# A change to a kernel

A Trainium2 kernel in raw Bass. Each change is traced through the code before it is run; then its result is given, and at the end why.

## The inputs

From the reference program:

~~~python
kernel_name = 'mk_perceiver_d2_seqx_r8_e46d29'
~~~

The reference program's inputs, by name, type and shape:

~~~text
x: float32 [64, 32, 128]
ctx_1024: float32 [64, 257, 128]
mask_Bx1x1xS2_fk0: float32 [64, 1, 1, 257]
mask_BxS2_bk0: bool [64, 257]
L0_xattn_Wq: float32 [128, 128]
L0_xattn_bq: float32 [128]
L0_xattn_Wk: float32 [128, 128]
L0_xattn_bk: float32 [128]
L0_xattn_Wv: float32 [128, 128]
L0_xattn_bv: float32 [128]
L0_xattn_Wo: float32 [128, 128]
L0_xattn_bo: float32 [128]
L0_attn_Wq: float32 [128, 128]
L0_attn_Wk: float32 [128, 64]
L0_attn_Wv: float32 [128, 64]
L0_attn_memory: float32 [64, 64]
L0_attn_memory_norm: float32 [64]
L0_attn_memory_weight: float32 [1]
L0_ffn_router_w: float32 [128, 8]
L0_ffn_router_b: float32 [8]
L0_ffn_w1: float32 [8, 128, 512]
L0_ffn_b1: float32 [8, 512]
L0_ffn_w2: float32 [8, 512, 128]
L0_ffn_b2: float32 [8, 128]
L1_xattn_Wq: float32 [128, 1024]
L1_xattn_Wkv: float32 [128, 2048]
L1_xattn_Wout: float32 [1024, 128]
L1_xattn_bout: float32 [128]
L1_xattn_g_media: float32 [128]
L1_xattn_b_media: float32 [128]
L1_xattn_g_latent: float32 [128]
L1_xattn_b_latent: float32 [128]
L1_attn_dw_w: float32 [128, 1, 4]
L1_attn_dw_b: float32 [128]
L1_attn_pw_w: float32 [128, 128]
L1_attn_pw_b: float32 [128]
L1_attn_ln1_g: float32 [128]
L1_attn_ln1_b: float32 [128]
L1_attn_f_w: float32 [384, 128]
L1_attn_f_b: float32 [384]
L1_attn_dp_w: float32 [128, 192]
L1_attn_ln2_g: float32 [128]
L1_attn_ln2_b: float32 [128]
L1_attn_mlp_w1: float32 [512, 128]
L1_attn_mlp_b1: float32 [512]
L1_attn_mlp_w2: float32 [128, 512]
L1_attn_mlp_b2: float32 [128]
L1_attn_ln3_g: float32 [128]
L1_attn_ln3_b: float32 [128]
L1_ffn_w_gate: float32 [512, 128]
L1_ffn_w_up: float32 [512, 128]
L1_ffn_w_down: float32 [128, 512]
~~~

## The kernel

This version passes the check below. Parts that the changes do not touch are left out, as marked.

~~~python
import concourse.bass as bass
from concourse import mybir
from contextlib import ExitStack
F32 = mybir.dt.float32
I32 = mybir.dt.int32
BF16 = mybir.dt.bfloat16
ALU = mybir.AluOpType
ACT = mybir.ActivationFunctionType
AXX = mybir.AxisListType.X
BATCH, LAT, D, CTX = 64, 32, 128, 257
TOK = BATCH * LAT
HEADS = 16
CHUNK = 512
NCH = TOK // CHUNK
TILES = TOK // 128
EPS = 1e-5
LOWEST = -3.3895313892515355e38
class Core:
    def __init__(self, nc, ctx):
        self.nc, self.ctx = nc, ctx
        self.bank = ctx.enter_context(nc.psum_tensor("bank", [128, 8, CHUNK], F32))
        self.xT = self.sb("xT", [128, TOK])
        self.yT = self.sb("yT", [128, TOK])
        self.ident = self.sb("ident", [128, 128])
# ... lines 25 to 31 left out
    def sb(self, name, shape, dt=F32, ctx=None):
        return (ctx or self.ctx).enter_context(self.nc.sbuf_tensor(name, shape, dt))
    def sem(self, name):
        return self.ctx.enter_context(self.nc.semaphore(name))
# ... lines 36 to 51 left out
        def sb(prefix, shapes, dt=F32):
            return {n: core.sb(f"{prefix}_{n}", shape, dt) for n, shape in shapes.items()}
# ... lines 54 to 121 left out
def layernorm(core, name, src, dst, gamma=None, beta=None, twice=False, room=None, fetch=None):
    nc = core.nc
    mean, var = core.bank[:, 0:4, :], core.bank[:, 4:8, :]
    with ExitStack() as own:
        sq, rstd = room or [core.sb(f"{name}_{n}", [128, TOK], ctx=own) for n in ("sq", "rstd")]
        mean_ready, centred, squared, var_ready, log_ready, rstd_ready, scaled = core.norm_sems
        before = core.norms * NCH
        core.norms += 1
        spent, spent_sems = core.spent, core.spent_sems
        core.spent, core.spent_sems = ExitStack(), []
# ... lines 132 to 161 left out
        def _(act):
            nc.scalar.preload_act_table_set("natural_log_exp_and_others")
            for s in range(NCH + 1):
# ... lines 165 to 167 left out
                if s >= 1:
                    act.wait_ge(var_ready, before + s)
                    nc.scalar.activation(chunk(rstd, s - 1), var[:, s - 1, :], ACT.Ln, bias=(core.eps_twice if twice else core.eps)[:, 0:1],
                                         scale=1.0 + EPS if twice else 1.0).then_inc(log_ready, 1)
                    act.wait_ge(log_ready, before + s)
                    nc.scalar.activation(chunk(rstd, s - 1), chunk(rstd, s - 1), ACT.Exp, scale=-0.5).then_inc(rstd_ready, 1)
def cross_attention_0(core, t):
    nc = core.nc
    DH, GROUPS, RING = D // HEADS, 4, 4
    QUADS = BATCH // RING
    layernorm(core, "ln0", core.xT, core.yT)
    with ExitStack() as own:
        sb = lambda n, s, dt=F32: core.sb(n, s, dt, own)
        sem = core.stage_sem
        w = core.weights
        wq, wk, wv, wo, bias, bv = (w.a[n] for n in ("wq", "wk", "wv", "wo", "bias", "bv"))
        qT, oT = sb("a_qT", [128, TOK]), sb("a_oT", [128, TOK])
        own_head = sb("a_own_head", [128, 4])
        vl, vlast = sb("a_vl", [BATCH, 128]), sb("a_vlast", [128, BATCH, GROUPS, DH])
        ctT, low = sb("a_ctT", [128, RING, CTX]), sb("a_low", [128, RING, CTX])
        kT, qb = sb("a_kT", [128, 2, CTX]), sb("a_qb", [128, 2, 4, LAT])
        v = sb("a_v", [128, 2, 2, 4, GROUPS, DH + 1])
        P, nmax = sb("a_p", [128, 2, GROUPS, CTX]), sb("a_nmax", [128, 2, GROUPS])
        pT = sb("a_pT", [128, 2, 2, GROUPS, 4, LAT])
        edge = sb("a_edge", [128, 2, GROUPS, DH + 1])
        osum, orecip = sb("a_osum", [128, GROUPS, DH + 1]), sb("a_orecip", [128, GROUPS])
        orow = sb("a_orow", [128, BATCH, GROUPS, DH])
        S = [core.bank[:, g, 0:CTX] for g in range(GROUPS)]
        TP = [core.bank[:, 4 + k, :] for k in range(2)]
        KP, VP = core.bank[:, 6, 0:CTX], core.bank[:, 7, 0:256]
        OP = core.bank[:, 7, 256:256 + GROUPS * (DH + 1)].rearrange("p (g d) -> p g d", g=GROUPS)
        q_made, q_copied, head_step, vl_made, vl_copied = (sem(f"a_{n}") for n in ("q_made", "q_copied", "head_step", "vl_made", "vl_copied"))
        vl_stored, vl_loaded, ones_made = sem("a_vl_stored"), sem("a_vl_loaded"), sem("a_ones_made")
        ct_loaded, low_loaded = ([sem(f"a_{n}_loaded{r}") for r in range(RING)] for n in ("ct", "low"))
        qb_made, k_made, k_copied, v_made, v_copied = (sem(f"a_{n}") for n in ("qb_made", "k_made", "k_copied", "v_made", "v_copied"))
        s_made, masked, exp_made, edge_made = (sem(f"a_{n}") for n in ("s_made", "masked", "exp_made", "edge_made"))
        t_made, t_copied, o_made, o_kept = (sem(f"a_{n}") for n in ("t_made", "t_copied", "o_made", "o_kept"))
        inverted, scaled, turned, out_made = (sem(f"a_{n}") for n in ("inverted", "scaled", "turned", "out_made"))
# ... lines 206 to 234 left out
        with nc.Block() as block:
# ... lines 236 to 267 left out
            def _(pool):
                def queries(i, r, first=False):
# ... lines 270 to 275 left out
                def edges(i, r, first):
# ... lines 277 to 280 left out
                    probs = P[:, r % 2, :, CTX - 1:CTX]
# ... lines 282 to 287 left out
                def body(i, first, last):
                    for r in range(RING):
                        edges(i, r, first)
                        if not (last and r >= 2):
                            queries(i, r + 2)
                peeled(pool, QUADS, body)
            @block.tensor
            def _(pe):
                def keys(i, r, first=False):
# ... lines 297 to 301 left out
                def values(i, r, first=False):
                    n = i * RING + r
                    if not first:
                        pe.wait_ge(o_kept, n - 1)
                    for k in range(2):
                        ins = nc.tensor.matmul(VP[:, 128 * k:128 * k + 128], ctT[:, r % RING, 128 * k:128 * k + 128], wv[:], start=True, stop=True)
                    ins.then_inc(v_made, 1)
                def scores(i, r, first=False):
                    n = i * RING + r
                    pe.wait_ge(k_copied, n + 1)
                    pe.wait_ge(qb_made, n + 1)
                    if not first:
                        pe.wait_ge(masked, n * GROUPS)
                    for g in range(GROUPS):
                        rows = slice(32 * g, 32 * g + 32)
                        nc.tensor.matmul(S[g], qb[rows, r % 2].rearrange("p h q -> p (h q)"), kT[rows, r % 2, :], start=True, stop=True).then_inc(s_made, 1)
                def transposes(i, r, first=False):
                    n = i * RING + r
                    pe.wait_ge(exp_made, (n + 1) * GROUPS)
                    if not first:
                        pe.wait_ge(t_copied, n * 2)
                    for k in range(2):
                        for g in range(GROUPS):
                            ins = nc.tensor.transpose(TP[k][:, 128 * g:128 * g + 128], P[:, r % 2, g, 128 * k:128 * k + 128], core.ident[:])
                        ins.then_inc(t_made, 1)
                def output(i, r, last=False):
                    n = i * RING + r
                    pe.wait_ge(t_copied, (n + 1) * 2)
                    pe.wait_ge(v_copied, n + (1 if last else 2))
                    if last:
                        pe.wait_ge(o_kept, n)
                    for g in range(GROUPS):
                        for k in range(2):
                            for h in range(4):
                                ins = nc.tensor.matmul(OP[32 * h:32 * h + 32, g, :], pT[:, r % 2, k, g, h, :], v[:, r % 2, k, h, g, :],
                                                       start=(k == 0), stop=(k == 1))
                    ins.then_inc(o_made, 1)
                def body(i, first, last):
                    for r in range(RING):
                        if not (last and r == RING - 1):
                            scores(i, r + 1)
                        if not (first and r == 0):
                            output(i, r - 1)
                        if not (last and r >= RING - 2):
                            keys(i, r + 2)
                        transposes(i, r, first and r == 0)
                        if not (last and r == RING - 1):
                            values(i, r + 1, first and r == 0)
# ... lines 350 to 356 left out
            def _(act):
                def exponential(i, r, g):
                    n = i * RING + r
                    act.wait_ge(masked, n * GROUPS + (g + 1))
                    nc.scalar.activation(P[:, r % 2, g, :], P[:, r % 2, g, :], ACT.Exp, bias=nmax[:, r % 2, g:g + 1], scale=-1.0).then_inc(exp_made, 1)
                def transposed(i, r, k, first):
                    n = i * RING + r
                    act.wait_ge(t_made, n * 2 + (k + 1))
                    if not (first and r < 2):
                        act.wait_ge(o_made, n - 1)
                    nc.scalar.activation(pT[:, r % 2, k].rearrange("p g h q -> p (g h q)"), TP[k], ACT.Copy).then_inc(t_copied, 1)
                def body(i, first, last):
                    for r in range(RING):
                        ahead = not (last and r == RING - 1)
                        if ahead:
                            for g in range(2):
                                exponential(i, r + 1, g)
                        for k in range(2):
                            transposed(i, r, k, first)
                        if ahead:
                            for g in range(2, GROUPS):
                                exponential(i, r + 1, g)
                for g in range(GROUPS):
                    exponential(0, 0, g)
                peeled(act, QUADS, body)
            @block.vector
            def _(dve):
                def mask(i, r, first=False):
                    n = i * RING + r
                    dve.wait_ge(low_loaded[r % RING], (i + r // RING) * 16 + 16)
                    if not first:
                        dve.wait_ge(t_made, (n - 1) * 2)
                        dve.wait_ge(edge_made, n - 1)
                    for g in range(GROUPS):
                        dve.wait_ge(s_made, n * GROUPS + (g + 1))
                        nc.vector.nop(nofuse=True)
                        nc.vector.tensor_tensor_reduce(P[:, r % 2, g, :], S[g], low[:, r % RING, :], -1.0, 3.4e38, ALU.add, ALU.min,
                                                       accum_out=nmax[:, r % 2, g:g + 1]).then_inc(masked, 1)
                def keys(i, r, first=False):
                    n = i * RING + r
                    dve.wait_ge(k_made, n + 1)
                    if not first:
                        dve.wait_ge(s_made, (n - 1) * GROUPS)
                    nc.vector.tensor_scalar(kT[:, r % 2, :], KP, bias[:, 1:2], None, ALU.add).then_inc(k_copied, 1)
                def values(i, r, first=False):
                    n = i * RING + r
                    dve.wait_ge(v_made, n + 1)
                    if not first:
                        dve.wait_ge(o_made, n - 1)
                    nc.vector.tensor_tensor(v[:, r % 2, :, :, :, 0:DH].rearrange("p k h g d -> p k (h g) d"), VP.rearrange("p (k h d) -> p k h d", k=2, d=DH),
                                            bv[:].rearrange("p (h d) -> p h d", d=DH).unsqueeze(1).broadcast_to([128, 2, HEADS, DH]), ALU.add).then_inc(v_copied, 1)
                def add_edge(i, r, last=False):
                    n = i * RING + r
                    if last:
                        dve.wait_ge(scaled, n)
                    dve.wait_ge(edge_made, n + 1)
                    dve.wait_ge(o_made, n + 1)
                    nc.vector.tensor_tensor(osum[:], OP, edge[:, r % 2], ALU.add).then_inc(o_kept, 1)
                def divide(i, r):
                    n = i * RING + r
                    dve.wait_ge(o_kept, n + 1)
                    nc.vector.reciprocal(orecip[:], osum[:, :, DH]).then_inc(inverted, 1)
                    dve.wait_ge(inverted, n + 1)
                    nc.vector.tensor_tensor(orow[:, bass.ds(n, 1)].rearrange("p a g d -> p (a g) d"), osum[:, :, 0:DH], orecip[:].unsqueeze(2).broadcast_to([128, GROUPS, DH]), ALU.mult).then_inc(scaled, 1)
                def body(i, first, last):
                    for r in range(RING):
                        if not (last and r == RING - 1):
# ... lines 424 to 426 left out
                        if not (last and r >= RING - 2):
                            keys(i, r + 2)
                        if not (first and r == 0):
                            divide(i, r - 1)
                        if not (last and r == RING - 1):
                            values(i, r + 1, first and r == 0)
                keys(0, 0, True)
                keys(0, 1, True)
                dve.wait_ge(ones_made, 1)
                values(0, 0, True)
                mask(0, 0, True)
                peeled(dve, QUADS, body)
                add_edge(QUADS, -1, True)
                divide(QUADS, -1)
        with nc.Block() as block:
            @block.vector
            def _(dve):
                for c in range(NCH):
                    nc.vector.transpose(chunk(oT, c), chunk(orow[:].rearrange("p b g d -> p (b g d)"), c)).then_inc(turned, 1)
                for c in range(NCH):
                    dve.wait_ge(out_made, c + 1)
                    nc.vector.scalar_tensor_tensor(chunk(core.xT, c), core.bank[:, c, :], bias[:, 3:4], chunk(core.xT, c),
                                                   ALU.add, ALU.add)
            @block.tensor
            def _(pe):
                for c in range(NCH):
                    pe.wait_ge(turned, c + 1)
                    nc.tensor.matmul(core.bank[:, c, :], wo[:], chunk(oT, c), start=True, stop=True).then_inc(out_made, 1)
def memory_attention_0(core, t):
    nc = core.nc
    DH, KV = 8, 64
    GROUPS = BATCH // 4
    layernorm(core, "ln1", core.xT, core.yT)
    with ExitStack() as own:
        sb = lambda n, s, dt=F32: core.sb(n, s, dt, own)
        sem = core.sem
        wq, wk, wv, mem, norm_col, gate = (core.weights.b[n] for n in ("wq", "wk", "wv", "mem", "norm_col", "gate"))
        w_loaded = core.weights.b_loaded
        norm = sb("b_norm", [128, 2])
# ... lines 466 to 472 stand in the diff
            @block.gpsimd
            def _(pool):
                step = 0
                def select(m, base, pattern, by):
                    nonlocal step
                    pool.wait_ge(mask_step, step)
                    nc.gpsimd.affine_select(out=m, in_=m, compare_op=ALU.is_ge, fill=0.0, base=base, pattern=pattern,
                                            channel_multiplier=by).then_inc(mask_step, 1)
# ... lines 481 to 487 stand in the diff
                                        pattern=[[-2, TILES], [-1, 2], [0, KV]], channel_multiplier=1).then_inc(mask_step, 1)
                step += 1
                for g in range(4):
# ... lines 491 to 498 stand in the diff
                for n, w in enumerate((wq, wk)):
                    for c in range(NCH):
                        nc.tensor.matmul(core.bank[:, n * NCH + c, :], w[:], chunk(core.yT, c), start=True, stop=True).then_inc(q_made, 1)
            @block.vector
            def _(dve):
                nc.vector.memset(norm[:], 0.0).then_inc(gate_step, 1)
                nc.vector.memset(gate[:, 1:2], 0.0).then_inc(gate_step, 1)
                dve.wait_ge(w_loaded, 128)
                dve.wait_ge(gate_step, 2)
                for r in range(2):
                    rows = slice(KV * r, KV * r + KV)
                    nc.vector.tensor_copy(norm[rows, r:r + 1], norm_col[rows, :])
                for n, dst in enumerate((qT, kT)):
                    for c in range(NCH):
                        dve.wait_ge(q_made, n * NCH + c + 1)
                        nc.vector.tensor_copy(chunk(dst, c), core.bank[:, n * NCH + c, :]).then_inc(q_copied, 1)
# ... lines 515 to 517 left out
                nc.vector.reciprocal(gate[:, 2:3], gate[:, 2:3]).then_inc(gate_step, 1)
                dve.wait_ge(gate_step, 5)
                nc.vector.tensor_scalar(gate[:, 3:4], gate[:, 2:3], -1.0, 1.0, ALU.mult, ALU.add)
            @block.scalar
            def _(act):
                act.wait_ge(w_loaded, 128)
                act.wait_ge(gate_step, 2)
                nc.scalar.activation(gate[:, 1:2], gate[:, 0:1], ACT.Exp, scale=-1.0).then_inc(gate_step, 1)
        with ExitStack() as loop:
            sb = lambda n, s, dt=F32: core.sb(n, s, dt, loop)
# ... lines 528 to 547 stand in the diff
            block = loop.enter_context(nc.Block())
            def due(n, delay):
                c, rest = divmod(n - delay, STEP)
                return c if rest == 0 and 0 <= c < NCH else None
            @block.gpsimd
            def _(pool):
                def body(i, first, last):
                    for j in range(2):
                        n = i * 2 + j
                        if not first:
                            pool.wait_ge(s_made, n - 1)
# ... lines 559 to 612 stand in the diff
                            ins = nc.tensor.matmul(DEN[:, 2 * m:2 * m + 2], high[:, 512 * c + 128 * m:512 * c + 128 * m + 128], norm[:], start=True, stop=True)
                        ins.then_inc(num_made, 1)
                    c = due(n, 3)
# ... lines 616 to 683 stand in the diff
                        act.wait_ge(elu_made, c + 1)
                        nc.scalar.activation(chunk(low, c), NUM, ACT.Copy).then_inc(num_kept, 1)
                    c = due(n, 4)
                    if c is not None:
                        act.wait_ge(turned, c + 1)
# ... lines 689 to 741 stand in the diff
                        nc.vector.tensor_scalar(chunk(low, c), chunk(qT, c), 0.0, None, ALU.min).then_inc(clipped, 1)
                    c = due(n, 1)
                    if c is not None:
# ... lines 745 to 757 stand in the diff
                        nc.vector.tensor_tensor(chunk(low, c), chunk(low, c), SPREAD, ALU.mult).then_inc(weighed, 1)
# ... lines 759 to 785 stand in the diff
    def __init__(self, core, own):
        sb = lambda n, s, dt=F32: core.sb(n, s, dt, own)
        self.keyT = sb("x_keyT", [128, BATCH, CTX + LAT])
        self.affine = sb("x_affine", [128, 5])
        self.media, self.blank = sb("x_media", [128, 2, 128]), sb("x_blank", [128, 128])
        self.blank_made, self.blank_stored = core.sem("x_blank_made"), core.sem("x_blank_stored")
        self.wqk, self.wvo = sb("x_wqk", [128, HEADS, 128]), sb("x_wvo", [128, HEADS, 128])
        self.mask8, self.low = sb("x_mask8", [BATCH, CTX + LAT], mybir.dt.uint8), sb("x_low", [BATCH, CTX + LAT])
        self.low_dram = core.nc.dram_tensor("mask1_low", (BATCH, CTX + LAT), F32, kind="Internal").ap()
# ... lines 795 to 803 left out
def experts_0(core, t, cx):
    nc = core.nc
    E, HID, KCH, CHOICES = 8, 512, 4, 2
# ... lines 807 to 812 left out
    HEAD = 64
    BIG, BELOW_HALF = 1.5 * 2.0 ** 23, -255.0 / 512
    with ExitStack() as own:
        sb = lambda n, s, dt=F32: core.sb(n, s, dt, own)
# ... lines 817 to 833 left out
        taken = 44 * (CTX + LAT)
# ... lines 835 to 847 left out
        best, top, pick = (scratch(TILES) for _ in range(3))
        chosen, weighed = scratch(CHOICES * TILES, E), scratch(CHOICES * TILES, E)
        whole, parts128, ones, before = (scratch(128) for _ in range(4))
# ... lines 851 to 857 left out
        assert taken <= BATCH * (CTX + LAT)
        at_row = core.yT[:].bitcast(BF16).rearrange("p (n r) -> p n r", r=128)
        wide = lambda v: v.unsqueeze(2).broadcast_to([128, TILES, E])
# ... lines 861 to 872 left out
        def fetch(sp):
# ... lines 874 to 877 left out
            sp.dma_start(cx.media[:].rearrange("p n d -> p (n d)"), t["L1_xattn_media"].broadcast_to([128, 256])).then_inc(affine_loaded, 16)
# ... lines 879 to 881 left out
        sem = core.stage_sem
# ... lines 883 to 888 left out
        top_made, exp_made, gates_made, diagonals = (sem(f"c_{n}") for n in ("top_made", "exp_made", "gates_made", "diagonals"))
# ... lines 890 to 893 left out
        measured, summed, logged, rooted, centred, turned, kept = (
# ... lines 895 to 897 left out
        UP, Y, XT, TC = ([core.bank[:, 2 * n + r, :] for r in range(2)] for n in range(4))
# ... lines 899 to 975 left out
        def _(pe):
# ... lines 977 to 1045 left out
            for s in range(SLOTS + 1):
                if s % 4 == 0 and s < SLOTS:
                    _, values = nc.values_load_multi_w_load_instructions(weight_at[0:1, s:s + 4], engines=(mybir.EngineType.PE,), min_val=0, max_val=(E - 1) * WIDTH)
# ... lines 1049 to 1067 left out
        def _(act):
            def keep_product(n):
                dst, scale = ((cx.wqk, HEAD ** -0.5), (cx.wvo, 1.0))[n]
# ... lines 1071 to 1094 left out
            def keep_keys(u):
                act.wait_ge(turned, u + 1)
                if u == LAST:
                    keys, src = cx.keyT[:, :, CTX + LAT - 1], TC[u % 2][:, 0:BATCH]
                else:
                    keys = cx.keyT[:, 4 * (u // 2):4 * (u // 2) + 4, 128 * (u % 2):128 * (u % 2) + 128].rearrange("p b (r k) -> p b r k", r=4)
# ... lines 1101 to 1123 left out
        def _(dve):
# ... lines 1125 to 1151 left out
            def normalise(u):
                rows, tiles = rows_of(u)
                at = slot_of(u)
                dve.wait_ge(rooted, u + 1)
                for m in range(tiles):
                    ins = v.tensor_scalar(ct[0:rows, at, m, :], ct[0:rows, at, m, :], moments[0:rows, at, m, 0:1], rstd[0:rows, at, m:m + 1],
                                          ALU.subtract, ALU.mult)
                ins.then_inc(centred, 1)
# ... lines 1160 to 1223 left out
            def load_places(s):
                _, values = nc.values_load_multi_w_load_instructions(weight_at[0:1, s:s + 4], engines=(mybir.EngineType.DVE,), min_val=0, max_val=(E - 1) * WIDTH)
# ... lines 1226 to 1251 left out
def cross_attention_1(core, t, cx):
    nc = core.nc
    KEYS, BLOCKS = CTX + LAT, 10
    GROUPS = 4
# ... lines 1256 to 1259 left out
        sb = lambda n, s, dt=F32: core.sb(n, s, dt, own)
        sem = core.stage_sem
# ... lines 1262 to 1267 left out
        P, pT = sb("d_p", [128, 2, GROUPS, BLOCKS * 32]), sb("d_pT", [128, 2, GROUPS, BLOCKS * 32])
        nmax, total, rtotal = (sb(f"d_{n}", [128, 2, GROUPS]) for n in ("nmax", "total", "rtotal"))
        a, latent_part = sb("d_a", [128, 2, HEADS, 4, LAT]), sb("d_latent_part", [128, 4, 128])
        S = [core.bank[:, n, 0:KEYS] for n in (0, 1)]
# ... lines 1272 to 1275 left out
        lat_turned, lat_kept, lat_stored = (sem(f"d_lat_{n}") for n in ("turned", "kept", "stored"))
        padded, latents_placed = sem("d_padded"), sem("d_latents_placed")
        q_made, q_copied = sem("d_q_made"), sem("d_q_copied")
        s_made, max_made, exp_made, recip, normed, turned = (sem(f"d_{n}") for n in ("s_made", "max_made", "exp_made", "recip", "normed", "turned"))
        o_made, o_copied, out_made, out_added = (sem(f"d_{n}") for n in ("o_made", "o_copied", "out_made", "out_added"))
# ... lines 1281 to 1318 left out
                def normalise(i, u):
                    b, g = divmod(u, GROUPS)
                    pool.wait_ge(recip, i * UNITS + (u + 1))
                    p = P[:, b % 2, g, 0:KEYS]
                    nc.gpsimd.tensor_tensor(p, p, rtotal[:, b % 2, g:g + 1].broadcast_to([128, KEYS]), ALU.mult).then_inc(normed, 1)
                nc.gpsimd.tensor_copy(keyT[:, :, CTX - 1:EDGE], latT[:].rearrange("p (b q) -> p b q", b=BATCH)).then_inc(latents_placed, 1)
                nc.gpsimd.memset(P[:, :, :, KEYS:BLOCKS * 32], 0.0).then_inc(padded, 1)
                def body(i, first, last):
                    for u in range(UNITS):
                        normalise(i, u)
# ... lines 1329 to 1341 left out
                def scores(i, b, g, first):
                    u = b * GROUPS + g
                    if g == 0 and b % 4 == 0:
                        pe.wait_ge(q_copied, (i * 2 + b // 4) * 4 + 4)
                    if not (first and u < 2):
                        pe.wait_ge(max_made, i * UNITS + (u - 1))
                    nc.tensor.matmul(S[u % 2], q[:, b // 4, b % 4, 4 * g:4 * g + 4, :].rearrange("p h q -> p (h q)"),
                                     keyT[:, bass.ds(i * EIGHT + b, 1), :].rearrange("p a k -> p (a k)"), start=True, stop=True).then_inc(s_made, 1)
# ... lines 1350 to 1407 left out
                def exponential(i, u):
                    b, g = divmod(u, GROUPS)
                    act.wait_ge(max_made, i * UNITS + (u + 1))
                    p = P[:, b % 2, g, 0:KEYS]
                    nc.scalar.activation(p, p, ACT.Exp, bias=nmax[:, b % 2, g:g + 1], scale=-1.0,
                                         accum_out=total[:, b % 2, g:g + 1]).then_inc(exp_made, 1)
# ... lines 1414 to 1419 left out
                def body(i, first, last):
                    for b in range(EIGHT):
                        for g in range(GROUPS):
                            exponential(i, b * GROUPS + g)
                        if not (last and b >= 4):
                            queries(i, b)
                        if not (first and b == 0):
                            latent_means(i, b - 1)
# ... lines 1428 to 1443 left out
                def invert(i, u):
                    b, g = divmod(u, GROUPS)
                    dve.wait_ge(exp_made, i * UNITS + (u + 1))
                    nc.vector.reciprocal(rtotal[:, b % 2, g:g + 1], total[:, b % 2, g:g + 1]).then_inc(recip, 1)
# ... lines 1448 to 1501 left out
    core.spent, core.spent_sems = ExitStack(), []
    with ExitStack() as own:
        own.enter_context(spent)
        sb = lambda n, s, dt=F32: core.sb(n, s, dt, own)
        sem = core.sem
        cols, fb, pw, fw, dpa, dpb, w1, w2 = (core.weights.e[n] for n in ("cols", "fb", "pw", "fw", "dpa", "dpb", "w1", "w2"))
        fneg, fhalf, eps_twice = sb("e_fneg", [128, 4]), sb("e_fhalf", [128, 4]), sb("e_eps_twice", [128, 1])
        hT, taps, conv_bias = sb("e_hT", [128, TOK]), sb("e_taps", [128, K, 128]), sb("e_conv_bias", [128, 1])
        sq, rstd, both = sb("e_sq", [128, TOK]), sb("e_rstd", [128, TOK]), sb("e_both", [128, TOK])
        kept, new, cand, seq = (sb(f"e_{n}", [128, 2, 3, CHUNK]) for n in ("kept", "new", "cand", "seq"))
        mid = sb("e_mid", [128, 2, KCH, CHUNK])
        xT, yT = core.xT, core.yT
# ... lines 1514 to 1523 left out
        up_made, act_made, down_made, summed, finished = (sem(f"e_{n}") for n in ("up_made", "act_made", "down_made", "summed", "finished"))
# ... lines 1525 to 1833 left out
def quantised_ffn_1(core, t, z):
# ... lines 1835 to 1839 left out
    with ExitStack() as own:
        sb = lambda n, s, dt=F32: core.sb(n, s, dt, own)
        sem = core.sem
# ... lines 1843 to 1848 left out
        most, mult, sd = (sb(f"f_{n}", [128, TILES]) for n in ("most", "mult", "sd"))
        Y, X = [core.bank[:, n, :] for n in range(4)], [core.bank[:, n, :] for n in range(4, 8)]
# ... lines 1851 to 1854 left out
        gu_made, silu_made, h_made, most_made, pair_step, mult_made, rounded, clipped, t_made, t_copied, d_made, finished = (
            sem(f"f_{n}") for n in ("gu_made", "silu_made", "h_made", "most_made", "pair_step", "mult_made", "rounded", "clipped", "t_made", "t_copied", "d_made", "finished"))
# ... lines 1857 to 2021 left out
        core = Core(nc, ctx)
        core.weights = Weights(core)
# ... lines 2024 to 2069 left out
    cols = [a[f"L1_attn_{n}"] for n in ("ln1_g", "ln1_b", "ln2_g", "ln2_b", "ln3_g", "ln3_b", "pw_b", "mlp_b2", "dw_b")]
# ... lines 2071 to 2094 left out
~~~

## The check

Each version is built for the chip and then run in the instruction-level simulator with its race detector on. The run must end, and the outputs must be finite and agree with the reference within bounds. A version can fail by a data race, a semaphore race, a deadlock, NaN or inf, wrong values, a read of memory that it has not written, or a refusal by the build. The simulator fills memory that was never written with NaN and refuses most reads of bytes that still belong to an earlier tile.

## Change 1, to the kernel above

~~~diff
--- before.py
+++ after.py
@@ -466,7 +466,7 @@
         place = sb("b_place", [2 * TILES, TILES, 2, KV])
         qT, kT, aT = sb("b_qT", [128, TOK]), sb("b_kT", [128, TOK]), sb("b_aT", [128, TOK])
         own_head = sb("b_own_head", [128, 4])
-        key_scale = sb("b_key_scale", [128, 4])
+        query_scale = sb("b_query_scale", [128, 4])
         gate_step, mask_step = sem("b_gate_step"), sem("b_mask_step")
         q_made, q_copied = sem("b_q_made"), sem("b_q_copied")
         with nc.Block() as block:
@@ -481,7 +481,7 @@
                     step += 1
                 nc.gpsimd.memset(own_head[:], 1.0).then_inc(mask_step, 1)
                 nc.gpsimd.memset(place[:], 0.0).then_inc(mask_step, 1)
-                nc.gpsimd.memset(key_scale[:], DH ** -0.5).then_inc(mask_step, 1)
+                nc.gpsimd.memset(query_scale[:], DH ** -0.5).then_inc(mask_step, 1)
                 step = 3
                 pool.wait_ge(mask_step, step)
                 nc.gpsimd.affine_select(out=place[:], in_=place[:], compare_op=ALU.not_equal, fill=1.0, base=0,
@@ -491,8 +491,8 @@
                     rows = own_head[32 * g:32 * g + 32, :]
                     select(rows, 0, [[-DH, 4]], 1)
                     select(rows, DH - 1, [[DH, 4]], -1)
-                select(key_scale[:], 0, [[-32, 4]], 1)
-                select(key_scale[:], 31, [[32, 4]], -1)
+                select(query_scale[:], 0, [[-32, 4]], 1)
+                select(query_scale[:], 31, [[32, 4]], -1)
             @block.tensor
             def _(pe):
                 pe.wait_ge(w_loaded, 128)
@@ -528,20 +528,21 @@
             qb = sb("b_qb", [128, 2, 4, 4, LAT])
             kb = sb("b_kb", [128, 2, 4, 4, LAT])
             yg = sb("b_yg", [128, 2, 4, 4, LAT])
-            vb = sb("b_vb", [128, 2, 4, 128])
+            v = sb("b_v", [128, 2, 4, 4, DH + 1])
             p = sb("b_p", [128, 2, 4, 4, LAT])
             pT = sb("b_pT", [128, 2, 4, 128])
-            top, total, rtotal = (sb(f"b_{n}", [128, 2, 16]) for n in ("top", "total", "rtotal"))
-            odiag = sb("b_odiag", [128, 2, 4, 4, LAT])
-            S = [core.bank[:, n, :].rearrange("p (c k) -> p c k", k=LAT) for n in (0, 1)]
-            TP, OP, VP = (core.bank[:, n, :].rearrange("p (b k) -> p b k", b=4) for n in (2, 3, 4))
-            qb_made, yg_made, vb_cleared, v_made, v_copied, s_made = (sem(f"b_{n}") for n in ("qb_made", "yg_made", "vb_cleared", "v_made", "v_copied", "s_made"))
-            top_made, shifted, exp_made, summed, recip, normed = (sem(f"b_{n}") for n in ("top_made", "shifted", "exp_made", "summed", "recip", "normed"))
-            t_made, t_copied, o_made, o_masked, o_copied = (sem(f"b_{n}") for n in ("t_made", "t_copied", "o_made", "o_masked", "o_copied"))
+            top, rtotal = sb("b_top", [128, 2, 16]), sb("b_rtotal", [128, 16])
+            orow = sb("b_orow", [128, 16, DH])
+            S = core.bank[:, 0, :].rearrange("p (c k) -> p c k", k=LAT)
+            TP, VP = (core.bank[:, n, :].rearrange("p (b k) -> p b k", b=4) for n in (1, 2))
+            OP = core.bank[:, 4:8, 0:4 * (DH + 1)].rearrange("p h (b d) -> p b h d", b=4)
+            qb_made, yg_made, ones_made, v_made, v_copied, s_made = (sem(f"b_{n}") for n in ("qb_made", "yg_made", "ones_made", "v_made", "v_copied", "s_made"))
+            top_made, shifted, exp_made = (sem(f"b_{n}") for n in ("top_made", "shifted", "exp_made"))
+            t_made, t_copied, o_made, o_inverted, o_scaled, o_turned = (sem(f"b_{n}") for n in ("t_made", "t_copied", "o_made", "o_inverted", "o_scaled", "o_turned"))
             low, high = sb("b_low", [128, TOK]), sb("b_high", [128, TOK])
             inverse, inverse_t = sb("b_inverse", [128, 8]), sb("b_inverse_t", [8, 128])
-            NUM, SPREAD = core.bank[:, 5, :], core.bank[:, 7, :]
-            DEN, TURNED = core.bank[:, 6, 0:8], core.bank[0:8, 6, 128:256]
+            NUM, SPREAD = core.bank[:, 3, :], core.bank[:, 3, :]
+            DEN, TURNED = core.bank[:, 4, 256:264], core.bank[0:8, 5, 256:384]
             clipped, relu_made, expd, elu_made, num_made, num_kept, inverted, turned, turned_kept, spread, weighed, chain = (
                 sem(f"b_{n}") for n in ("clipped", "relu_made", "expd", "elu_made", "num_made", "num_kept", "inverted", "turned", "turned_kept", "spread", "weighed", "chain"))
             STEP = 3
@@ -559,54 +560,61 @@
                         toks = bass.ds(n * 128, 128)
                         queries, keys = (m[:, toks].rearrange("p (b q) -> p b q", b=4) for m in (qT, kT))
                         for g in range(4):
-                            nc.gpsimd.tensor_tensor(kb[:, j, :, g, :], keys, key_scale[:, g:g + 1].unsqueeze(2).broadcast_to([128, 4, LAT]), ALU.mult)
-                            ins = nc.gpsimd.tensor_tensor(qb[:, j, :, g, :], queries, own_head[:, g:g + 1].unsqueeze(2).broadcast_to([128, 4, LAT]), ALU.mult)
+                            nc.gpsimd.tensor_tensor(kb[:, j, :, g, :], keys, own_head[:, g:g + 1].unsqueeze(2).broadcast_to([128, 4, LAT]), ALU.mult)
+                            ins = nc.gpsimd.tensor_tensor(qb[:, j, :, g, :], queries, query_scale[:, g:g + 1].unsqueeze(2).broadcast_to([128, 4, LAT]), ALU.mult)
                         ins.then_inc(qb_made, 1)
-                nc.gpsimd.memset(vb[:], 0.0).then_inc(vb_cleared, 1)
+                nc.gpsimd.memset(v[:], 1.0).then_inc(ones_made, 1)
                 unrolled(GROUPS // 2, body)
             @block.tensor
             def _(pe):
-                def transposes(i, j, first=False):
-                    n = i * 2 + j
-                    pe.wait_ge(normed, n + 1)
-                    if not first:
+                def transposes(n):
+                    pe.wait_ge(exp_made, n + 1)
+                    if n >= 1:
                         pe.wait_ge(t_copied, n)
                     for b in range(4):
-                        ins = nc.tensor.transpose(TP[:, b, :], p[:, j % 2, b].rearrange("p c k -> p (c k)"), core.ident[:])
+                        ins = nc.tensor.transpose(TP[:, b, :], p[:, n % 2, b].rearrange("p c k -> p (c k)"), core.ident[:])
                     ins.then_inc(t_made, 1)
-                def scores(i, j, first):
-                    n = i * 2 + j
+                def scores(n):
+                    j = n % 2
                     pe.wait_ge(qb_made, n + 1)
-                    if not first:
-                        pe.wait_ge(shifted, n - 1)
+                    if n >= 1:
+                        pe.wait_ge(shifted, n)
                     for b in range(4):
-                        ins = nc.tensor.matmul(S[j].rearrange("p (b g) k -> p b (g k)", b=4)[:, b, :], qb[:, j, b].rearrange("p h q -> p (h q)"),
-                                               kb[:, j, b].rearrange("p g k -> p (g k)"), start=True, stop=True)
+                        ins = nc.tensor.matmul(S.rearrange("p (b h) k -> p b (h k)", b=4)[:, b, :], qb[:, j, b].rearrange("p g q -> p (g q)"),
+                                               kb[:, j, b].rearrange("p h k -> p (h k)"), start=True, stop=True)
                     ins.then_inc(s_made, 1)
-                def output(i, j, first=False):
-                    n = i * 2 + j
+                def output(n):
                     pe.wait_ge(t_copied, n + 1)
                     pe.wait_ge(v_copied, n + 1)
-                    if not first:
-                        pe.wait_ge(o_masked, n)
+                    if n >= 1:
+                        pe.wait_ge(o_scaled, n)
+                    c = due(n + 1, 3)
+                    if c is not None:
+                        pe.wait_ge(inverted, c + 1)
+                    c = due(n + 1, 4)
+                    if c is not None:
+                        pe.wait_ge(turned_kept, c + 1)
                     for b in range(4):
-                        ins = nc.tensor.matmul(OP[:, b, :], vb[:, j % 2, b, :], pT[:, j % 2, b, :], start=True, stop=True)
+                        for g in range(4):
+                            for h in range(4):
+                                rows, cols = slice(32 * h, 32 * h + 32), slice(32 * g, 32 * g + 32)
+                                ins = nc.tensor.matmul(OP[cols, b, h, :], pT[rows, n % 2, b, cols], v[rows, n % 2, b, g, :], start=True, stop=True)
                     ins.then_inc(o_made, 1)
-                def values(i, j, first):
-                    n = i * 2 + j
-                    if not (first and j == 0):
+                def values(n):
+                    if n >= 1:
                         pe.wait_ge(v_copied, n)
                     pe.wait_ge(yg_made, n + 1)
                     for b in range(4):
-                        ins = nc.tensor.matmul(VP[:, b, :], yg[:, j, b].rearrange("p r q -> p (r q)"), wv[:], start=True, stop=True)
+                        ins = nc.tensor.matmul(VP[:, b, :], yg[:, n % 2, b].rearrange("p r q -> p (r q)"), wv[:], start=True, stop=True)
                     ins.then_inc(v_made, 1)
-                    retrieve(n)
                 def retrieve(n):
+                    if n >= 1:
+                        pe.wait_ge(o_scaled, n)
                     c = due(n, 2)
                     if c is not None:
                         pe.wait_ge(elu_made, c + 1)
                         if c:
-                            pe.wait_ge(num_kept, c)
+                            pe.wait_ge(weighed, c)
                             pe.wait_ge(turned_kept, c)
                         nc.tensor.matmul(NUM, mem[:], chunk(high, c), start=True, stop=True)
                         for m in range(4):
@@ -616,68 +624,49 @@
                     if c is not None:
                         pe.wait_ge(inverted, c + 1)
                         nc.tensor.transpose(TURNED, inverse[:], core.ident[:]).then_inc(turned, 1)
-                    c = due(n, 5)
+                    c = due(n, 4)
                     if c is not None:
                         pe.wait_ge(turned_kept, c + 1)
-                        if c:
-                            pe.wait_ge(weighed, c)
+                        pe.wait_ge(num_kept, c + 1)
                         for m in range(4):
                             ins = nc.tensor.matmul(SPREAD[:, 128 * m:128 * m + 128], place[0:8, m].rearrange("r s d -> r (s d)"), inverse_t[:], start=True, stop=True)
                         ins.then_inc(spread, 1)
-                def body(i, first, last):
-                    for j in range(2):
-                        if not first:
-                            transposes(i, j - 2)
-                        scores(i, j, first)
-                        if not first:
-                            output(i, j - 2)
-                        values(i, j, first)
-                body(0, True, False)
-                transposes(1, -2, True)
-                scores(1, 0, False)
-                output(1, -2, True)
-                values(1, 0, False)
-                transposes(1, -1)
-                scores(1, 1, False)
-                output(1, -1)
-                values(1, 1, False)
-                for i in range(2, GROUPS // 2):
-                    body(i, False, False)
-                for j in (-2, -1):
-                    transposes(GROUPS // 2, j)
-                    output(GROUPS // 2, j)
+                for n in range(GROUPS):
+                    if n >= 1:
+                        transposes(n - 1)
+                    scores(n)
+                    if n >= 1:
+                        output(n - 1)
+                    values(n)
+                    retrieve(n)
+                transposes(GROUPS - 1)
+                output(GROUPS - 1)
             @block.scalar
             def _(act):
-                def transposed(i, j):
-                    act.wait_ge(t_made, i * 2 + j + 1)
-                    nc.scalar.activation(pT[:, j % 2], TP, ACT.Copy).then_inc(t_copied, 1)
-                def masked(i, j, first=False):
-                    act.wait_ge(o_made, i * 2 + j + 1)
-                    if not first:
-                        act.wait_ge(o_copied, i * 2 + j - 1)
+                def transposed(n):
+                    act.wait_ge(t_made, n + 1)
+                    nc.scalar.activation(pT[:, n % 2], TP, ACT.Copy).then_inc(t_copied, 1)
+                def exponential(n):
+                    act.wait_ge(shifted, n + 1)
+                    nc.scalar.activation(p[:, n % 2], p[:, n % 2], ACT.Exp).then_inc(exp_made, 1)
+                def values(n):
+                    act.wait_ge(v_made, n + 1)
                     for h in range(4):
-                        ins = nc.scalar.activation(odiag[:, j % 2, :, h, :], OP[:, :, 32 * h:32 * h + 32], ACT.Copy, scale=own_head[:, h:h + 1])
-                    ins.then_inc(o_masked, 1)
-                def exponential(i, j):
-                    act.wait_ge(shifted, i * 2 + j + 1)
-                    nc.scalar.activation(p[:, j], p[:, j], ACT.Exp).then_inc(exp_made, 1)
-                def values(i, j):
-                    act.wait_ge(v_made, i * 2 + j + 1)
-                    for g in range(4):
-                        rows = slice(32 * g, 32 * g + 32)
-                        ins = nc.scalar.activation(vb[rows, j, :, rows], VP[rows, :, rows], ACT.Copy)
+                        rows = slice(32 * h, 32 * h + 32)
+                        ins = nc.scalar.activation(v[rows, n % 2, :, :, 0:DH], VP[rows].rearrange("p b (g h d) -> p b g h d", g=4, h=4)[:, :, :, h, :], ACT.Copy)
                     ins.then_inc(v_copied, 1)
-                def tokens(i, j, first=False):
-                    if not first:
-                        act.wait_ge(v_made, i * 2 + j - 1)
-                    feats = core.yT[:, bass.ds((i * 2 + j) * 128, 128)].rearrange("p (b q) -> p b q", b=4)
-                    nc.scalar.activation(yg[:, j], feats.unsqueeze(2).broadcast_to([128, 4, 4, LAT]), ACT.Copy).then_inc(yg_made, 1)
-                def retrieve(n):
+                def tokens(n):
+                    if n >= 2:
+                        act.wait_ge(v_made, n - 1)
+                    feats = core.yT[:, 128 * n:128 * n + 128].rearrange("p (b q) -> p b q", b=4)
+                    nc.scalar.activation(yg[:, n % 2], feats.unsqueeze(2).broadcast_to([128, 4, 4, LAT]), ACT.Copy).then_inc(yg_made, 1)
+                def features(n):
                     c = due(n, 0)
                     if c is not None:
                         nc.scalar.activation(chunk(high, c), chunk(qT, c), ACT.Relu).then_inc(relu_made, 1)
                         act.wait_ge(clipped, c + 1)
                         nc.scalar.activation(chunk(low, c), chunk(low, c), ACT.Exp).then_inc(expd, 1)
+                def retrieve(n):
                     c = due(n, 3)
                     if c is not None:
                         act.wait_ge(num_made, c + 1)
@@ -689,53 +678,42 @@
                         if c:
                             act.wait_ge(spread, c)
                         nc.scalar.activation(inverse_t[:], TURNED, ACT.Copy).then_inc(turned_kept, 1)
-                act.wait_ge(vb_cleared, 1)
-                for j in range(2):
-                    tokens(0, j, True)
-                    exponential(0, j)
-                    values(0, j)
-                    retrieve(j)
-                for j in range(2):
-                    tokens(1, j)
-                    transposed(1, j - 2)
-                    exponential(1, j)
-                    masked(1, j - 2, True)
-                    values(1, j)
-                    retrieve(2 + j)
-                for i in range(2, GROUPS // 2):
-                    for j in range(2):
-                        tokens(i, j)
-                        transposed(i, j - 2)
-                        exponential(i, j)
-                        masked(i, j - 2)
-                        values(i, j)
-                        retrieve(i * 2 + j)
-                for j in (-2, -1):
-                    transposed(GROUPS // 2, j)
-                    masked(GROUPS // 2, j)
+                act.wait_ge(ones_made, 1)
+                for n in range(GROUPS + 1):
+                    if n >= 1:
+                        values(n - 1)
+                        transposed(n - 1)
+                    if n < GROUPS:
+                        retrieve(n)
+                        tokens(n)
+                        exponential(n)
+                        features(n)
             @block.vector
             def _(dve):
-                def shift(i, j):
-                    n = i * 2 + j
+                def invert(n):
+                    c = due(n, 3)
+                    if c is not None:
+                        dve.wait_ge(num_made, c + 1)
+                        if c:
+                            dve.wait_ge(turned, c)
+                        nc.vector.reciprocal(inverse[:], DEN).then_inc(inverted, 1)
+                def shift(n):
+                    j = n % 2
                     dve.wait_ge(s_made, n + 1)
-                    nc.vector.tensor_reduce(top[:, j], S[j], AXX, ALU.max).then_inc(top_made, 1)
+                    nc.vector.tensor_reduce(top[:, j], S, AXX, ALU.max).then_inc(top_made, 1)
                     dve.wait_ge(top_made, n + 1)
-                    nc.vector.tensor_tensor(p[:, j].rearrange("p b c k -> p (b c) k"), S[j], top[:, j].unsqueeze(2).broadcast_to([128, 16, LAT]),
+                    nc.vector.tensor_tensor(p[:, j].rearrange("p b c k -> p (b c) k"), S, top[:, j].unsqueeze(2).broadcast_to([128, 16, LAT]),
                                             ALU.subtract).then_inc(shifted, 1)
-                def normalise(i, j):
-                    n, jj = i * 2 + j, j % 2
-                    probs = p[:, jj].rearrange("p b c k -> p (b c) k")
-                    dve.wait_ge(exp_made, n + 1)
-                    nc.vector.tensor_reduce(total[:, jj], probs, AXX, ALU.add).then_inc(summed, 1)
-                    dve.wait_ge(summed, n + 1)
-                    nc.vector.reciprocal(rtotal[:, jj], total[:, jj]).then_inc(recip, 1)
-                    dve.wait_ge(recip, n + 1)
-                    nc.vector.tensor_tensor(probs, probs, rtotal[:, jj].unsqueeze(2).broadcast_to([128, 16, LAT]), ALU.mult).then_inc(normed, 1)
-                def output(i, j):
-                    n = i * 2 + j
-                    dve.wait_ge(o_masked, n + 1)
-                    nc.vector.tensor_reduce(aT[:, bass.ds(n * 128, 128)].rearrange("p (b q) -> p b q", b=4),
-                                            odiag[:, j % 2].rearrange("p b h q -> p b q h"), AXX, ALU.add).then_inc(o_copied, 1)
+                def output(n):
+                    dve.wait_ge(o_made, n + 1)
+                    nc.vector.reciprocal(rtotal[:].rearrange("p (b h) -> p b h", b=4), OP[:, :, :, DH]).then_inc(o_inverted, 1)
+                    dve.wait_ge(o_inverted, n + 1)
+                    if n >= 1:
+                        dve.wait_ge(o_turned, n)
+                    nc.vector.tensor_tensor(orow[:].rearrange("p (b h) d -> p b h d", b=4), OP[:, :, :, 0:DH],
+                                            rtotal[:].rearrange("p (b h) -> p b h", b=4).unsqueeze(3).broadcast_to([128, 4, 4, DH]), ALU.mult).then_inc(o_scaled, 1)
+                    dve.wait_ge(o_scaled, n + 1)
+                    nc.vector.transpose(aT[:, 128 * n:128 * n + 128], orow[:].rearrange("p c d -> p (c d)")).then_inc(o_turned, 1)
                 def retrieve(n):
                     c = due(n, 0)
                     if c is not None:
@@ -745,13 +723,7 @@
                         dve.wait_ge(relu_made, c + 1)
                         dve.wait_ge(expd, c + 1)
                         nc.vector.scalar_tensor_tensor(chunk(high, c), chunk(low, c), -1.0, chunk(high, c), ALU.add, ALU.add).then_inc(elu_made, 1)
-                    c = due(n, 3)
-                    if c is not None:
-                        dve.wait_ge(num_made, c + 1)
-                        if c:
-                            dve.wait_ge(turned, c)
-                        nc.vector.reciprocal(inverse[:], DEN).then_inc(inverted, 1)
-                    c = due(n, 6)
+                    c = due(n, 5)
                     if c is not None:
                         dve.wait_ge(num_kept, c + 1)
                         dve.wait_ge(spread, c + 1)
@@ -759,27 +731,18 @@
                         dve.wait_ge(weighed, c + 1)
                         nc.vector.scalar_tensor_tensor(chunk(core.xT, c), chunk(low, c), gate[:, 2:3], chunk(core.xT, c), ALU.mult, ALU.add).then_inc(chain, 1)
                 def attended(c):
-                    dve.wait_ge(o_copied, 4 * c + 4)
+                    dve.wait_ge(o_turned, 4 * c + 4)
                     dve.wait_ge(chain, c + 1)
                     nc.vector.scalar_tensor_tensor(chunk(core.xT, c), chunk(aT, c), gate[:, 3:4], chunk(core.xT, c), ALU.mult, ALU.add)
-                def body(i, outputs):
-                    for j in range(2):
-                        if not (isinstance(i, int) and i == j == 0):
-                            normalise(i, j - 1)
-                        shift(i, j)
-                        if j >= 2 - outputs:
-                            output(i, j - 3)
-                        retrieve(i * 2 + j)
-                        if (i * 2 + j) % 4 == 3 and i * 2 + j >= 7:
-                            attended((i * 2 + j - 7) // 4)
-                body(0, 0)
-                body(1, 1)
-                for i in range(2, GROUPS // 2):
-                    body(i, 2)
-                normalise(GROUPS // 2, -1)
-                output(GROUPS // 2, -3)
-                output(GROUPS // 2, -2)
-                output(GROUPS // 2, -1)
+                for n in range(GROUPS):
+                    invert(n)
+                    shift(n)
+                    if n >= 1:
+                        output(n - 1)
+                    retrieve(n)
+                    if n % 4 == 3 and n >= 7:
+                        attended((n - 7) // 4)
+                output(GROUPS - 1)
                 attended(NCH - 1)
 class Context:
     RING = 6
~~~

### Trace

1. Hunks, in order.
 - `key_scale` becomes `query_scale`: the allocation, the memset and both `select` calls.
 - Buffers: `vb`, `odiag` and `total` go. `v` [128,2,4,4,9], `orow` [128,16,8] and a single `rtotal` [128,16] come.
 - Banks: S 0, TP 1, VP 2, NUM and SPREAD both 3, OP 4 to 7 columns 0:36, DEN bank 4 columns 256:264, TURNED bank 5 columns 256:384.
 - Pool: masks swap between keys and queries; `v` gets memset 1.0.
 - PE: one flat loop, 64 small matmuls per output, new waits, spread at delay 4.
 - ACT: new order `values, transposed, retrieve, tokens, exponential, features`; `masked` is gone.
 - DVE: `invert` moves first, `normalise` goes, `output` divides and transposes, and weighing moves to delay 5.

2. Do the masks give the right heads? `own_head[p,h]` is 1 where (p%32)//8 == h. `query_scale[p,g]` is 8^-0.5 where p//32 == g. The scores put (g q) on partitions and (b, h k) on the free axis, summing only features 32g+8h to 32g+8h+7. That is head (g,h), scaled once. The `select` count is unchanged, so `step` still matches.

3. Layout of the output. Transposing `p[:, n % 2, b]` gives pT[(h k), b, (g q)]. ACT writes `v[rows, n % 2, :, :, 0:DH]` for rows of h from `[:, :, :, h, :]`, shapes [32,4,4,8] on both sides. VP holds tokens replicated in all four row blocks, so v[(h k), b, g, d] is head (g,h). The matmul has K=32, M=32, N=9 and lands at OP[(g q), b, h, :]. Column 8 is the row sum, because `nc.gpsimd.memset(v[:], 1.0)` covers all of `v` and ACT writes only 0:8. ACT opens with `act.wait_ge(ones_made, 1)`, and PE gets that order through `v_copied`.

4. Is `aT` right? `orow` is [(g q), (b h d)]. VectorE transposes 32×32 blocks independently, so block (g,b) becomes [8h+d, q] in place: feature 32g+8h+d, token 32b+q. This is the form that `attended` adds.

5. Do row tiles share a bank? The Trainium skill's PSUM page says TensorE writes from different row tiles of one tiling mode into one bank × quadrant can collide. Row tile h writes `OP[cols, b, h, :]`, which is bank 4+h, so each has its own bank. Column tiles in one bank use different quadrants. Every group is one `start=True, stop=True` matmul, so cleared bits lose nothing. `o_made` on the last matmul suffices because matmuls complete in program order.

6. Operands. The DVE reciprocal reads OP[:, :, :, 8] with b step 9 and h step 512, over four banks; the skill's advanced-details page allows one instruction to read several banks. The multiply has three free dimensions, one PSUM input and an SBUF broadcast. Partition starts are 0/32/64/96. Nothing illegal appears. SBUF shrinks: 4096 bytes of `odiag` go and `v` takes 1152 against 4096 for `vb`.

7. OP against DEN. `due` gives n = 2,5,8,11 for NUM/DEN. `retrieve(2)` first does `pe.wait_ge(o_scaled, 2)`, so output(1) is fully read before DEN is written in bank 4. The next OP write is output(2): due(3,3)=0, so it waits `inverted` ≥ 1. Same at n=11: output(11) has due(12,3)=3 and waits 4. DEN and OP never overlap on two engines.

8. OP against TURNED. `retrieve(3)` waits o_scaled ≥ 3 and then writes bank 5. Could ACT read TURNED while DVE reads OP in bank 5? output(3) has due(4,4)=0 and waits turned_kept ≥ 1, so DVE's next OP read follows ACT's copy. Last one: TURNED at n=12, output(12) has due(13,4)=3 and waits 4. The tail output(15) has due(16,3) with remainder 1 and due(16,4)=4, outside NCH; both are None.

9. Bank 3 is now shared. NUM c=0 at n=2, ACT copy at n=3, SPREAD at n=4 after `num_kept` ≥ 1 and `turned_kept` ≥ 1, DVE read at n=5. NUM c=1 at PE n=5 waits `weighed` ≥ 1. Cycle? DVE reaches retrieve(5) needing s_made 6, o_made 5, num_kept 1 and spread 1, all from PE work issued before retrieve(5) and ACT n=3. No cycle.

10. Deadlock over a whole trip, n=4. PE transposes(3) needs exp_made 4 from ACT n=3. ACT n=4: values(3) needs v_made 4 (PE n=3), transposed(3) needs t_made 4, retrieve(4) needs turned 1 (PE n=3), then tokens(4). PE scores(4) needs shifted 4, and output(3) needs t_copied 4, v_copied 4, o_scaled 3 and turned_kept 1. values(4) needs yg_made 5. DVE shift(4), output(3), then retrieve(4) needs expd 2 from ACT features(3), whose `clipped` 2 came from DVE n=3. At n=3, features waits on DVE retrieve(3), after output(2), which needs only earlier ACT work; PE output(2) also needs inverted 1 from DVE's `invert(3)`, fed by PE retrieve(2). At n=0 only scores, values and features run. ACT n=16 and PE's tail close at 16. All waits point backwards.

11. Double buffers with waits removed. p[n%2] is overwritten by DVE shift(n) after s_made n+1; scores(n) follows transposes(n-1) on PE, so transposes(n-2) has finished. pT[n%2] is rewritten after t_made n+1, which follows output(n-1). v[n%2] is rewritten after v_made n+1, also after output(n-1). yg waits v_made n-1. S waits shifted n, TP waits t_copied n, VP waits v_copied n, OP waits o_scaled n. The pool's qb/kb reuse waits s_made n-1.

12. DVE's own chain. The multiply waits o_inverted n+1 and o_turned n, and the transpose waits o_scaled n+1. `rtotal` is rewritten by a reciprocal after the o_scaled wait of the previous trip. `top[:, j]` is ordered through scores' `shifted` wait. `inverse` waits turned c, and `inverse_t` waits spread c.

13. Residual adds. chain comes at n=5,8,11,14; `attended` runs at n=7,11,15 and after the loop, with o_turned 4,8,12,16 against 7,11,15,16 issued. At n=11 c=1 needs chain 2, from n=8. Each chunk is added once. Softmax values stay finite: the row maximum gives exp(0)=1, so every softmax denominator is at least 1.

14. Weighing. No fault remains. The riskiest new access is the sharing of banks 4 and 5 between OP and DEN/TURNED; it is closed by `pe.wait_ge(o_scaled, n)` in `retrieve` and the `due(n + 1, 3)` and `due(n + 1, 4)` waits in `output`. The left-out lines of this stage are few and unchanged. The forecast is a pass.

Verdict before the run: it passes the check (chance of passing: 88 in 100).

### Result

The version passed the check.

## Why change 1 passed

A near version failed with a data race:

~~~text
PsumBankConflict: PSUM bank conflict (core 0): DVE READ(bank) and the earlier PE WRITE(bank) both use PSUM bank 1, partitions 0-31, and nothing orders them: the earlier instruction is PE instruction #3206 and engine DVE is only synchronized with PE instructions through #3197.
Prior Instruction I-2506 :  PE Matmult out=[dt.float32@bank_set+774:[[4096, 128], [1, 2]]] in=[dt.float32@b_norm_set:[[2, 128], [1, 2]], dt.float32@b_high_set+384:[[2048, 128], [1, 128]]] start_tensor_calc=True stop_tensor_calc=True tile_size=(128, 128) tile_position=(0, 0)  update:S[b_num_made]++1
[cut]
~~~

From that version to this one:

~~~diff
--- before.py
+++ after.py
@@ -535,6 +535,6 @@
             orow = sb("b_orow", [128, 16, DH])
             S = core.bank[:, 0, :].rearrange("p (c k) -> p c k", k=LAT)
-            TP, VP = (core.bank[:, n, :].rearrange("p (b k) -> p b k", b=4) for n in (2, 4))
-            OP = core.bank[:, 1::2, 0:4 * (DH + 1)].rearrange("p h (b d) -> p b h d", b=4)
+            TP, VP = (core.bank[:, n, :].rearrange("p (b k) -> p b k", b=4) for n in (1, 2))
+            OP = core.bank[:, 4:8, 0:4 * (DH + 1)].rearrange("p h (b d) -> p b h d", b=4)
             qb_made, yg_made, ones_made, v_made, v_copied, s_made = (sem(f"b_{n}") for n in ("qb_made", "yg_made", "ones_made", "v_made", "v_copied", "s_made"))
             top_made, shifted, exp_made = (sem(f"b_{n}") for n in ("top_made", "shifted", "exp_made"))
@@ -542,6 +542,6 @@
             low, high = sb("b_low", [128, TOK]), sb("b_high", [128, TOK])
             inverse, inverse_t = sb("b_inverse", [128, 8]), sb("b_inverse_t", [8, 128])
-            NUM, SPREAD = core.bank[:, 6, :], core.bank[:, 6, :]
-            DEN, TURNED = core.bank[:, 1, 256:264], core.bank[0:8, 3, 256:384]
+            NUM, SPREAD = core.bank[:, 3, :], core.bank[:, 3, :]
+            DEN, TURNED = core.bank[:, 4, 256:264], core.bank[0:8, 5, 256:384]
             clipped, relu_made, expd, elu_made, num_made, num_kept, inverted, turned, turned_kept, spread, weighed, chain = (
                 sem(f"b_{n}") for n in ("clipped", "relu_made", "expd", "elu_made", "num_made", "num_kept", "inverted", "turned", "turned_kept", "spread", "weighed", "chain"))
@@ -589,4 +589,10 @@
                     if n >= 1:
                         pe.wait_ge(o_scaled, n)
+                    c = due(n + 1, 3)
+                    if c is not None:
+                        pe.wait_ge(inverted, c + 1)
+                    c = due(n + 1, 4)
+                    if c is not None:
+                        pe.wait_ge(turned_kept, c + 1)
                     for b in range(4):
                         for g in range(4):
@@ -603,4 +609,6 @@
                     ins.then_inc(v_made, 1)
                 def retrieve(n):
+                    if n >= 1:
+                        pe.wait_ge(o_scaled, n)
                     c = due(n, 2)
                     if c is not None:
@@ -683,4 +691,11 @@
             @block.vector
             def _(dve):
+                def invert(n):
+                    c = due(n, 3)
+                    if c is not None:
+                        dve.wait_ge(num_made, c + 1)
+                        if c:
+                            dve.wait_ge(turned, c)
+                        nc.vector.reciprocal(inverse[:], DEN).then_inc(inverted, 1)
                 def shift(n):
                     j = n % 2
@@ -709,10 +724,4 @@
                         dve.wait_ge(expd, c + 1)
                         nc.vector.scalar_tensor_tensor(chunk(high, c), chunk(low, c), -1.0, chunk(high, c), ALU.add, ALU.add).then_inc(elu_made, 1)
-                    c = due(n, 3)
-                    if c is not None:
-                        dve.wait_ge(num_made, c + 1)
-                        if c:
-                            dve.wait_ge(turned, c)
-                        nc.vector.reciprocal(inverse[:], DEN).then_inc(inverted, 1)
                     c = due(n, 5)
                     if c is not None:
@@ -727,4 +736,5 @@
                     nc.vector.scalar_tensor_tensor(chunk(core.xT, c), chunk(aT, c), gate[:, 3:4], chunk(core.xT, c), ALU.mult, ALU.add)
                 for n in range(GROUPS):
+                    invert(n)
                     shift(n)
                     if n >= 1:
~~~

The riskiest place is `retrieve(n)` on PE. It writes DEN (columns 256:264 of bank 4) or TURNED (bank 5), while DVE `output(n - 1)` may still be reading OP, which spans banks 4 to 7. The PSUM page makes bank × quadrant the unit of conflict, so disjoint columns do not help.

In the near version OP held banks 1, 3, 5 and 7, and DEN lay in bank 1. The named write, `@bank_set+774`, is 512 + 256 + 6: DEN, m=3. Its input `b_high_set+384` makes it c=0, at n=2. DVE was synchronized through #3197. If each matmul takes one number, four of `values(2)`, one NUM and four DEN lead to #3206, so #3197 ends `output(1)`. The reader is likely DVE's `output(1)`, held only by `o_made`.

The line that now orders this pair is `pe.wait_ge(o_scaled, n)` in `retrieve`. The next OP write is held by the `inverted` and `turned_kept` waits in PE `output`. The `inverted` wait needs `invert(n)` ahead of DVE's `output(n - 1)`: at its old place PE `output(2)` would wait for `inverted` 1 while DVE waited for `o_made` 3 (not run). Moving the banks alone would leave the sharing.

On a chip. No chip run of this version is shown, and a pass in the simulator leaves that open.

The trace in hindsight. The forecast was right. Steps 7 and 8 decided it: they pair OP with DEN and TURNED in both directions, and their `due` values and wait counts recount correctly. One phrase is false, in step 10: "At n=0 only scores, values and features run". `tokens(0)`, `exponential(0)` and `shift(0)` run too; the absence of a cycle does not depend on it. Step 10 also leaves out the `o_scaled` 4 wait of `retrieve(4)`, which DVE `output(3)` meets from `o_made` 4. The pass settles for the checker the reciprocal over four banks and the 32-row tiles of steps 5 and 6.

To carry over. When a PSUM tensor comes to span banks that other small results occupy, check each writer of those banks against readers on other engines in both directions, by bank and quadrant, and check that the added waits stand after their producers in each engine's order.
